# A change to a kernel

A Trainium2 kernel in raw Bass. Each change is traced through the code before it is run; then its result is given, and at the end why.

## The inputs

From the reference program:

~~~python
kernel_name = 'mk_adj_ffn_d1_adj_r2_e4d03a'
~~~

The reference program's inputs, by name, type and shape:

~~~text
x: float32 [16, 512, 256]
adj: float32 [16, 512, 512]
L0_gnn_W1: float32 [512, 256]
L0_gnn_b1: float32 [512]
L0_gnn_gamma: float32 [512]
L0_gnn_beta: float32 [512]
L0_gnn_W2: float32 [256, 512]
L0_gnn_b2: float32 [256]
L0_ffn_weight: float32 [256, 256]
~~~

## The kernel

This version passes the check below. Parts that the changes do not touch are left out, as marked.

~~~python
import concourse.bass as bass
from concourse import mybir
from concourse.alu_op_type import AluOpType as ALU
from contextlib import ExitStack
def adjacency_gnn_then_fp8_ffn(nc, x, adj, W1, b1, gamma, beta, W2, b2, ffn_w, out):
    FP32, FP16, BF16, U32 = mybir.dt.float32, mybir.dt.float16, mybir.dt.bfloat16, mybir.dt.uint32
    ACT = mybir.ActivationFunctionType
    AX = mybir.AxisListType
    ALL_REDUCE_MAX = bass.bass_isa.ReduceOp.max
    PART = 128
    G, C, D = x.shape
    F = W1.shape[0]
    TILES = C // PART
    DT = D // PART
    FT = F // PART
    assert (TILES, DT, FT) == (4, 2, 4) and G % 2 == 0 and G >= 6 and W2.shape == (D, F) and ffn_w.shape == (D, D)
    PAIRS = TILES // 2
    EPS = 1e-5
    FP8_MAX = 448.0
    AMAX_FLOOR = 1e-12
    SMALLEST = 1.2e-38
    M_SCALE = 64.0
    Z_DOWN = 1.0 / 16.0
    Z_SCALE = M_SCALE * Z_DOWN
    W_SCALE = 256.0
    X_DOWN = 1.0 / 16.0
    X_SCALE = W_SCALE * X_DOWN
    EXPONENT = 0x7F800000
    WEIGHT_FLOOR = 1e-30
    ROUND_FLOOR = 1.5 * 2.0 ** -6
    ROUND_SCALE = float(2 ** 20 - 1)
    W_PAD = 4
    U_STRIDE = D + 2
    x_dram = x.rearrange("g (p k) d -> g p k d", k=TILES)
    adj_dram = adj.rearrange("g (p k) e -> g p k e", k=TILES)
    out_dram = out.rearrange("g (p k) d -> g p k d", k=TILES)
    edge_w_dram = adj[:, 0, :]
    with ExitStack() as ctx:
        def sb(name, shape, dt):
            return ctx.enter_context(nc.sbuf_tensor(name, shape, dt))
        rows = sb("rows", [PART, 240], FP32)
        taken = [0]
        def small(*shape):
            size = 1
            for s in shape:
                size *= s
            at, taken[0] = taken[0], taken[0] + size
            part = rows[:, at:at + size]
            return part if len(shape) == 1 else part.rearrange("p (a b) -> p a b", b=shape[1])
        def sem(name):
            return ctx.enter_context(nc.semaphore(name))
        x1 = sb("x1", [PART, G, TILES, D], FP32)
# ... lines 53 to 55 left out
        w2_hi = sb("w2_hi", [PART, FT, D], FP16)
        w2_lo = sb("w2_lo", [PART, FT, D], FP16)
# ... lines 58 to 61 left out
        beta_col = sb("beta_col", [PART, FT], FP32)
        ident = sb("ident", [PART, PART], FP32)
# ... lines 64 to 69 left out
        adj_in = sb("adj_in", [PART, TILES, C], FP32)
        H = [sb(f"H{p}", [PART, TILES, C], FP16) for p in range(2)]
        HT = [sb(f"HT{p}", [PART, TILES, C], FP16) for p in range(2)]
        u = sb("u", [PART, TILES, D], FP32)
        u_hi = sb("u_hi", [PART, TILES, U_STRIDE], FP16)
        u_lo = sb("u_lo", [PART, TILES, D], FP16)
        m_hi = sb("m_hi", [PART, TILES, D], FP16)
        m_lo = sb("m_lo", [PART, TILES, D], FP16)
# ... lines 78 to 94 left out
        count64 = small(TILES)
        binv64 = small(TILES)
# ... lines 97 to 117 left out
        w_amax = small(4)
# ... lines 119 to 122 left out
        w_mul = small(4)
        dinv_mul = small(2)
        bias_mul = small(1)
        bias_col = small(DT)
# ... lines 127 to 131 left out
        w2T_raw = setup[:, 3072:4096].rearrange("p (k d) -> p k d", k=FT)
        w2g_raw = setup[:, 4096:5120].rearrange("p (k d) -> p k d", k=FT)
        edge_rows = setup[:, 5120:5632]
# ... lines 135 to 140 left out
        ffn_raw = setup[:, 7168:7680]
# ... lines 142 to 145 left out
        q_nat = [HT[p][:, 0:2, :].rearrange("p a b -> p (a b)").bitcast(BF16) for p in range(2)]
        qT = [HT[p][:, 2:4, :].bitcast(BF16) for p in range(2)]
        bank = [ctx.enter_context(nc.psum_tensor(f"bank{i}", [PART, 512], FP32)) for i in range(8)]
        p_banks = [bank[0], bank[1], bank[2], bank[0]]
        p2_banks = [bank[1], bank[2], bank[0], bank[1]]
        o_banks = [bank[2], bank[0], bank[1], bank[2]]
        t_banks = [bank[3], bank[4], bank[5], bank[3]]
# ... lines 153 to 159 left out
        x_in, adj_fetched = sem("x_in"), sem("adj_fetched")
        w1_in, w2_in, ffn_in, edge_in, vec_in = sem("w1_in"), sem("w2_in"), sem("ffn_in"), sem("edge_in"), sem("vec_in")
        ident_zero, ident_done, consts_done, ident16_done = sem("ident_zero"), sem("ident_done"), sem("consts_done"), sem("ident16_done")
        edge_rows_zero, edge_rows_T, setup_vec = sem("edge_rows_zero"), sem("edge_rows_T"), sem("setup_vec")
        w1_T, w2_T, bias_T = sem("w1_T"), sem("w2_T"), sem("bias_T")
        w1T_copied, w2T_copied = sem("w1T_copied"), sem("w2T_copied")
        amax_rows, amax_all, scales_done = sem("amax_rows"), sem("amax_all"), sem("scales_done")
        w2g_done, bias_col_psum, bias_col_done, bias_out = sem("w2g_done"), sem("bias_col_psum"), sem("bias_col_done"), sem("bias_out")
        w1_hi_done, w2_hi_done, weights_done, edge_w_done, bias_done = (
            sem("w1_hi_done"), sem("w2_hi_done"), sem("weights_done"), sem("edge_w_done"), sem("bias_done"))
# ... lines 170 to 174 left out
        H_done, HT_psum, HT_done, edge_w_copied = sem("H_done"), sem("HT_psum"), sem("HT_done"), sem("edge_w_copied")
        p_psum, binv_done, m_hi_done, m_lo_done = sem("p_psum"), sem("binv_done"), sem("m_hi_done"), sem("m_lo_done")
        z_psum, z_hi_done, z_lo_done = sem("z_psum"), sem("z_hi_done"), sem("z_lo_done")
        d_psum, dve_chain = sem("d_psum"), sem("dve_chain")
# ... lines 179 to 191 left out
        def wait(eng, semaphore, count):
            if isinstance(count, int) and count <= 0:
                return
            eng.wait_ge(semaphore, count)
        def run_steps(eng, step):
            for n in range(3):
                step(n, n % 2, n)
            with eng.Fori(3, G - 2, 2) as n:
                step(n, 1, None)
                step(n + 1, 0, None)
            for n in range(G - 1, G + 2):
                step(n, n % 2, n)
        def run_ffn_steps(eng, step):
            for n in range(2):
                step(n, n % 2, n)
            with eng.Fori(2, G - 3, 2) as n:
                step(n, 0, None)
                step(n + 1, 1, None)
            for n in range(G - 2, G + 2):
                step(n, n % 2, n)
        def first_order(at):
            if at == 1:
                return ((True, (0, 1, 2, 3)), (False, (0, 1, 2, 3)))
            return ((True, (0, 1, 2)), (False, (0, 1, 2)), (True, (3,)), (False, (3,)))
        def live(at, g_ahead):
            return at is None or 0 <= at + g_ahead < G
        @block.sync
        def _(sp):
            sp.dma_start(x1[:, 0, :, :], x_dram[0]).then_inc(x_in, 16)
            sp.dma_start(adj_in[:, :, :], adj_dram[0]).then_inc(adj_fetched, 16)
            sp.dma_start(w1_raw, W1.rearrange("(k p) d -> p k d", p=PART)).then_inc(w1_in, 16)
            sp.dma_start(w2_raw, W2.rearrange("(k p) f -> p k f", p=PART)).then_inc(w2_in, 16)
            sp.dma_start(ffn_raw.rearrange("p (k d) -> p k d", k=DT), ffn_w.rearrange("(k p) d -> p k d", p=PART)).then_inc(ffn_in, 16)
            def fetch(g):
                wait(sp, x_in, 16 * g)
                sp.dma_start(x1[:, bass.ds(g, 1), :, :], x_dram[bass.ds(g, 1)].rearrange("g p k d -> p g k d")).then_inc(x_in, 16)
                wait(sp, H_done, g)
                sp.dma_start(adj_in[:, :, :], adj_dram[bass.ds(g, 1)].rearrange("g p k e -> p (g k) e")).then_inc(adj_fetched, 16)
            with sp.Fori(1, G) as g:
                fetch(g)
            with sp.Fori(0, G) as g:
                sp.wait_ge(y_done, (g + 1) * PAIRS)
                sp.dma_start(out_dram[bass.ds(g, 1)].rearrange("g p k d -> p g k d"), x1[:, bass.ds(g, 1), :, :]).then_inc(out_stored, 16)
            sp.wait_ge(out_stored, 16 * G)
        @block.gpsimd
        def _(pool):
# ... lines 238 to 247 left out
            def x_inverse_std(g):
                pool.wait_ge(x_moments, g + 1)
                nc.gpsimd.tensor_tensor(x_var[:, :], x_mv[:, :, 1], eps_col[:, :], ALU.add).then_inc(x_var_done, 1)
                pool.wait_ge(x_var_done, g + 1)
                nc.gpsimd.tensor_tensor(x_rstd[:, :], x_var[:, :], minus_half[:, :], ALU.pow).then_inc(x_rstd_done, 1)
            def u_low(g):
                pool.wait_ge(u_hi_done, g + 1)
                wait(pool, p_psum, TILES * g)
                nc.gpsimd.tensor_tensor(u_lo[:, :, :], u[:, :, :], u_hi[:, :, 0:D], ALU.subtract).then_inc(u_lo_done, 1)
            def make_base(g):
                nc.gpsimd.tensor_tensor(u[:, :, :], u[:, :, :], b2_all[:, :].unsqueeze(1).to_broadcast([PART, TILES, D]), ALU.add).then_inc(base_half, 1)
                pool.wait_ge(base_half, g + 1)
                nc.gpsimd.tensor_tensor(pool_gate[:, :], eps_col[:, :], eps_col[:, :], ALU.add)
                base = x1[:, bass.ds(g, 1), :, :].rearrange("p g k d -> p (g k) d")
                nc.gpsimd.tensor_tensor(base, base, u[:, :, :], ALU.add).then_inc(base_done, 1)
            def fetch_edge_w(g):
                wait(pool, d_psum, g)
                nc.gpsimd.tensor_copy(edge_w_now[:, :, :], edge_w[:, :, bass.ds(g, 1), :].rearrange("p k g c -> p (k g) c")).then_inc(edge_w_copied, 1)
            def normalise_h(g):
                pool.wait_ge(sq_done, TILES * (g + 1))
                nc.gpsimd.tensor_tensor(h_var[:, :], h_sq[:, :], one_by_f[:, :], ALU.mult).then_inc(h_var_done, 1)
                pool.wait_ge(h_var_done, 2 * g + 1)
                nc.gpsimd.tensor_tensor(h_var[:, :], h_var[:, :], eps_col[:, :], ALU.add).then_inc(h_var_done, 1)
                pool.wait_ge(h_var_done, 2 * g + 2)
                nc.gpsimd.tensor_tensor(h_rstd[:, :], h_var[:, :], minus_half[:, :], ALU.pow).then_inc(h_rstd_done, 1)
                pool.wait_ge(h_rstd_done, g + 1)
                nc.gpsimd.tensor_tensor(h_shift[:, :], h_neg_mean[:, :], h_rstd[:, :], ALU.mult).then_inc(h_shift_done, 1)
                pool.wait_ge(h_shift_done, g + 1)
                nc.gpsimd.tensor_tensor(pool_gate[:, :], eps_col[:, :], eps_col[:, :], ALU.add)
                for t in (2, 3):
                    nc.gpsimd.tensor_scalar(h[:, t, :], h[:, t, :], h_rstd[:, t:t + 1], h_shift[:, t:t + 1], ALU.mult, ALU.add).then_inc(h_done_pool, 1)
            def v_inverse_std(g):
                pool.wait_ge(v_moments, g + 1)
                nc.gpsimd.tensor_tensor(v_var[:, :], v_mv[:, :, 1], eps_col[:, :], ALU.add).then_inc(v_var_done, 1)
                nc.gpsimd.tensor_scalar(v_neg_mean[:, :], v_mv[:, :, 0], -1.0, 0.0, ALU.mult, ALU.add).then_inc(v_var_done, 1)
                pool.wait_ge(v_var_done, 2 * (g + 1))
                nc.gpsimd.tensor_tensor(v_rstd[:, :], v_var[:, :], minus_half[:, :], ALU.pow).then_inc(v_rstd_done, 1)
                pool.wait_ge(v_rstd_done, g + 1)
                nc.gpsimd.tensor_tensor(v_shift[:, :], v_neg_mean[:, :], v_rstd[:, :], ALU.mult).then_inc(v_shift_done, 1)
# ... lines 287 to 295 left out
            def step(n, par, at):
# ... lines 297 to 303 left out
                if at == 0:
                    pool.wait_ge(w2T_copied, PAIRS)
                    nc.gpsimd.tensor_tensor(w2g_raw, w2T_raw, gamma_col[:, :].unsqueeze(2).to_broadcast([PART, FT, D]),
                                            ALU.mult).then_inc(w2g_done, 1)
                if live(at, 0):
                    normalise_h(n)
                if at == 0:
                    pool.wait_ge(amax_rows, 4)
                    nc.gpsimd.partition_all_reduce(w_amax_all[:, 1:4], w_amax[:, 1:4], PART, ALL_REDUCE_MAX).then_inc(amax_all, 1)
                    make_base(1)
                if live(at, -1):
                    v_inverse_std(n - 1)
            run_steps(pool, step)
            pool.wait_ge(row_amax_done, 1)
            nc.gpsimd.partition_all_reduce(ffn_scale[:, 1:2], ffn_scale[:, 0:1], PART, ALL_REDUCE_MAX).then_inc(all_amax_done, 1)
            def ffn_step(n, par, at):
                if live(at, 0):
                    pool.wait_ge(q_sum_done, n + 1)
                    wait(pool, qT_psum, n - 1)
                    nc.gpsimd.tensor_tensor(q_nat[par], q_sum[par], q_rounder[par], ALU.subtract).then_inc(q_done, 1)
            run_ffn_steps(pool, ffn_step)
        @block.scalar
        def _(act):
# ... lines 327 to 333 left out
            def u_high(g):
                act.wait_ge(u_done, TILES * (g + 1))
                wait(act, p_psum, TILES * g)
                nc.scalar.activation(u_hi[:, :, 0:D], u[:, :, :], ACT.Copy).then_inc(u_hi_done, 1)
# ... lines 338 to 341 left out
            def step(n, par, at):
                for is_m, tiles in first_order(at):
                    for j in tiles:
                        if is_m and live(at, 0):
                            act.wait_ge(binv_done, TILES * n + j + 1)
                            nc.scalar.activation(m_hi[:, j, :], p_banks[j][:, 0:D], ACT.Copy, scale=binv64[:, j:j + 1]).then_inc(m_hi_done, 1)
                        if not is_m and live(at, -1):
                            act.wait_ge(hT_psum, TILES * (n - 1) + j + 1)
                            nc.scalar.activation(hT_hi[:, j, :], t_banks[j][:, :], ACT.Copy).then_inc(hT_hi_done, 1)
                if at == 0:
                    act.wait_ge(scales_done, 1)
                    for k in range(DT):
                        nc.scalar.activation(w1_hi[:, k, :], w1T_raw[:, k, :], ACT.Copy, scale=w_mul[:, 0:1]).then_inc(w1_hi_done, 1)
                if at == 1:
                    act.wait_ge(scales_done, 2)
                    nc.scalar.activation(w2_hi[:, :, :], w2g_raw, ACT.Copy, scale=w_mul[:, 1:2]).then_inc(w2_hi_done, 1)
                if live(at, 0):
                    for k in range(DT):
                        act.wait_ge(z_psum, DT * n + k + 1)
                        nc.scalar.activation(z_hi[:, k, :], z_banks[k][:, :], ACT.Copy, scale=Z_DOWN).then_inc(z_hi_done, 1)
                if at == 0:
                    for q in range(PAIRS):
# ... lines 364 to 382 left out
                for is_m, t in ((True, 0), (True, 1), (False, 0), (True, 2), (False, 1), (True, 3), (False, 2), (False, 3)):
                    if (is_m, t) == (False, 0) and live(at, 0):
                        act.wait_ge(mean_done, n + 1)
                    if is_m and live(at, -1):
                        act.wait_ge(p2_psum, TILES * (n - 1) + t + 1)
                        nc.scalar.activation(m_hi[:, t, :], p2_banks[t][:, 0:D], ACT.Copy, scale=binv[1 - par][:, t:t + 1]).then_inc(m2_hi_done, 1)
                    if not is_m and live(at, 0):
                        nc.scalar.activation(squares[t], h[:, t, :], ACT.Square, bias=h_neg_mean[:, t:t + 1],
                                             accum_out=h_sq[:, t:t + 1]).then_inc(sq_done, 1)
                if live(at, 0):
                    act.wait_ge(h_shift_done, n + 1)
                    for t in range(2):
                        nc.scalar.activation(h[:, t, :], h[:, t, :], ACT.Identity,
                                             bias=h_shift[:, t:t + 1], scale=h_rstd[:, t:t + 1]).then_inc(h_done, 1)
            run_steps(act, step)
            act.wait_ge(ffn_scales_done, 1)
            def magnitude(g, par, first):
                if not first:
                    act.wait_ge(q_rounder_done, g - 1)
                nc.scalar.activation(q_abs[par], v[:, bass.ds(g, 1), :, :].rearrange("p g k d -> p (g k d)"), ACT.Abs,
                                     scale=ffn_scale[:, 4:5]).then_inc(q_abs_done, 1)
            magnitude(0, 0, True)
            magnitude(1, 1, True)
            def ffn_step(n, par, at):
                if live(at, 2):
                    magnitude(n + 2, par, False)
                if live(at, 0):
                    act.wait_ge(qT_psum, n + 1)
                    wait(act, y_psum, PAIRS * (n - 1))
                    nc.scalar.activation(qT[par], qT_banks[par][:, :].bitcast(BF16).rearrange("p (k c) -> p k c", k=DT),
                                         ACT.Copy).then_inc(qT_done, 1)
            run_ffn_steps(act, ffn_step)
        @block.vector
        def _(dve):
            chain = [0]
            def link(ins, k=1):
                chain[0] += k
                ins.then_inc(setup_vec, 1)
                dve.wait_ge(setup_vec, chain[0])
# ... lines 422 to 427 left out
            def x_statistics(g):
                dve.wait_ge(x_in, 16 * (g + 1))
                nc.vector.memset(dve_gate[:, 0:1], 0.0)
                for t in range(TILES):
                    nc.vector.bn_stats(x_six[:, t, :], x1[:, bass.ds(g, 1), t, :].rearrange("p g d -> p (g d)")).then_inc(x_six_done, 1)
                dve.wait_ge(x_six_done, TILES * (g + 1))
                nc.vector.memset(dve_gate[:, 1:2], 0.0)
                for t in range(TILES):
                    ins = nc.vector.bn_aggr(x_mv[:, t, :], x_six[:, t, :])
                ins.then_inc(x_moments, 1)
            def make_u(g):
                dve.wait_ge(x_rstd_done, g + 1)
                wait(dve, base_done, g)
                for t in range(TILES):
                    nc.vector.tensor_scalar(u[:, t, :], x1[:, bass.ds(g, 1), t, :].rearrange("p g d -> p (g d)"),
                                            x_mv[:, t, 0:1], x_rstd[:, t:t + 1], ALU.subtract, ALU.mult).then_inc(u_done, 1)
            def make_mask(g, par):
                dve.wait_ge(adj_fetched, 16 * (g + 1))
                nc.vector.tensor_scalar(H[par][:, :, :], adj_in[:, :, :], 0.0, None, ALU.not_equal).then_inc(H_done, 1)
            x_statistics(0)
            make_u(0)
            make_mask(0, 0)
            dve.wait_ge(edge_rows_T, 1)
            edge_psum = bank[7][:, :].rearrange("p (k c) -> p k c", k=TILES)[:, :, 0:G]
            link(nc.vector.tensor_copy(edge_cols, edge_psum))
            nc.vector.tensor_copy(edge_w[:, :, :, 0], edge_cols).then_inc(edge_w_done, 1)
            dve.wait_ge(edge_w_done, 1)
            link(nc.vector.tensor_tensor(edge_rest, edge_cols, edge_w[:, :, :, 0], ALU.subtract))
            nc.vector.tensor_copy(edge_w[:, :, :, 1], edge_rest).then_inc(edge_w_done, 1)
            dve.wait_ge(edge_w_done, 2)
            link(nc.vector.tensor_tensor(edge_rest2, edge_rest, edge_w[:, :, :, 1], ALU.subtract))
            nc.vector.tensor_copy(edge_w[:, :, :, 2], edge_rest2).then_inc(edge_w_done, 1)
            dve.wait_ge(w1_in, 16)
            nc.vector.tensor_reduce(w_amax[:, 0:1], w1_raw, AX.XY, ALU.max, apply_absolute_value=True).then_inc(amax_rows, 1)
            x_statistics(1)
            def scale_w1():
                dve.wait_ge(amax_all, 1)
                link(nc.vector.tensor_scalar(w_safe[:, 0:1], w_amax_all[:, 0:1], WEIGHT_FLOOR, None, ALU.max))
                link(nc.vector.tensor_scalar(w_pow2[:, 0:1].bitcast(U32), w_safe[:, 0:1].bitcast(U32), EXPONENT, None, ALU.bitwise_and))
                link(nc.vector.reciprocal(w_inv[:, 0:1], w_pow2[:, 0:1]))
                nc.vector.tensor_scalar(w_mul[:, 0:1], w_inv[:, 0:1], W_SCALE, None, ALU.mult).then_inc(scales_done, 1)
                link(nc.vector.tensor_scalar(dinv_mul[:, 0:1], w_pow2[:, 0:1], 1.0 / (Z_SCALE * W_SCALE), None, ALU.mult))
            def magnitudes():
                dve.wait_ge(w2g_done, 1)
                nc.vector.tensor_reduce(w_amax[:, 1:2], w2g_raw, AX.XY, ALU.max, apply_absolute_value=True).then_inc(amax_rows, 1)
                dve.wait_ge(ffn_in, 16)
                nc.vector.tensor_reduce(w_amax[:, 3:4], ffn_raw, AX.X, ALU.max, apply_absolute_value=True).then_inc(amax_rows, 1)
                link(nc.vector.tensor_reduce(w_amax[:, 2:3], bias_col[:, :], AX.X, ALU.max, apply_absolute_value=True))
                nc.vector.tensor_scalar(w_amax[:, 2:3], w_amax[:, 2:3], 1.0 / F, None, ALU.mult).then_inc(amax_rows, 1)
            def scale_w2():
                dve.wait_ge(amax_all, 2)
                link(nc.vector.tensor_tensor(w_safe[:, 1:2], w_amax_all[:, 1:2], w_amax_all[:, 2:3], ALU.max))
                link(nc.vector.tensor_scalar(w_safe[:, 1:2], w_safe[:, 1:2], WEIGHT_FLOOR, None, ALU.max))
                link(nc.vector.tensor_scalar(w_pow2[:, 1:2].bitcast(U32), w_safe[:, 1:2].bitcast(U32), EXPONENT, None, ALU.bitwise_and))
                link(nc.vector.reciprocal(w_inv[:, 1:2], w_pow2[:, 1:2]))
                nc.vector.tensor_scalar(w_mul[:, 1:2], w_inv[:, 1:2], W_SCALE, None, ALU.mult).then_inc(scales_done, 1)
                nc.vector.tensor_scalar(bias_mul[:, :], w_inv[:, 1:2], X_SCALE, None, ALU.mult)
                link(nc.vector.tensor_scalar(dinv_mul[:, 1:2], w_pow2[:, 1:2], 1.0 / X_SCALE, None, ALU.mult))
                nc.vector.tensor_scalar(dinv2[0][:, :], dinv[:, :], dinv_mul[:, 1:2], None, ALU.mult).then_inc(dinv2_done, 1)
                link(nc.vector.tensor_scalar(bias_f, bias_f, bias_mul[:, :], None, ALU.mult))
                link(nc.vector.tensor_copy(bias_hi_f, bias_f))
                link(nc.vector.tensor_tensor(bias_lo_f, bias_f, bias_hi_f, ALU.subtract))
                for q in range(PAIRS):
                    nc.vector.tensor_copy(bias_row[0:1, q, :], bias_hi_f[0:1, :]).then_inc(bias_done, 1)
                    nc.vector.tensor_copy(bias_row[32:33, q, :], bias_lo_f[32:33, :]).then_inc(bias_done, 1)
            def round_ffn_weight():
                link(nc.vector.tensor_scalar(w_safe[:, 3:4], w_amax_all[:, 3:4], AMAX_FLOOR, None, ALU.max))
                link(nc.vector.reciprocal(w_inv[:, 3:4], w_safe[:, 3:4]))
                link(nc.vector.tensor_scalar(w_mul[:, 3:4], w_inv[:, 3:4], FP8_MAX, None, ALU.mult))
                link(nc.vector.reciprocal(ffn_scale[:, 6:7], w_mul[:, 3:4]))
                link(nc.vector.tensor_scalar(wq_in, ffn_raw, w_mul[:, 3:4], None, ALU.mult))
                link(nc.vector.scalar_tensor_tensor(wq_rounder, wq_in, -1.0, wq_in, ALU.mult, ALU.max))
                link(nc.vector.tensor_scalar(wq_rounder, wq_rounder, ROUND_FLOOR, ROUND_SCALE, ALU.max, ALU.mult))
                link(nc.vector.tensor_tensor(wq_sum, wq_in, wq_rounder, ALU.add))
                link(nc.vector.tensor_tensor(wq[:, :, :].rearrange("p k d -> p (k d)"), wq_sum, wq_rounder, ALU.subtract))
            def step(n, par, at):
                def maskT_out(j):
                    dve.wait_ge(HT_psum, 2 * n + j + 1)
                    nc.vector.tensor_copy(HT[par][:, 2 * j:2 * j + 2, :].rearrange("p a c -> p (a c)"),
                                          ht_banks[j][:, :].bitcast(FP16)).then_inc(HT_done, 1)
                def m_low(j):
                    dve.wait_ge(m_hi_done, TILES * n + j + 1)
                    nc.vector.scalar_tensor_tensor(m_lo[:, j, :], p_banks[j][:, 0:D], binv64[:, j:j + 1], m_hi[:, j, :],
                                                   ALU.mult, ALU.subtract).then_inc(m_lo_done, 1)
                def h_low(t):
                    dve.wait_ge(hT_hi_done, TILES * (n - 1) + t + 1)
                    nc.vector.tensor_tensor(hT_lo[:, t, :], t_banks[t][:, :], hT_hi[:, t, :], ALU.subtract).then_inc(hT_lo_done, 1)
                def invert_count(j):
                    dve.wait_ge(p_psum, TILES * n + j + 1)
                    nc.vector.tensor_scalar(count64[:, j:j + 1], p_banks[j][:, D:D + 1], 1.0, 1.0 / M_SCALE, ALU.max, ALU.mult).then_inc(dve_chain, 1)
                    dve.wait_ge(dve_chain, 5 * n + j + 1)
                    nc.vector.reciprocal(binv64[:, j:j + 1], count64[:, j:j + 1]).then_inc(binv_done, 1)
                m_before_h = ((maskT_out, 0), (invert_count, 0), (invert_count, 1), (m_low, 0), (invert_count, 2), (m_low, 1), (m_low, 2))
                h_before_m = ((h_low, 0), (h_low, 1))
                m_last = ((invert_count, 3), (maskT_out, 1), (m_low, 3))
                h_last = ((h_low, 2), (h_low, 3))
                order = m_before_h + m_last + h_before_m + h_last if at == 1 else m_before_h + h_before_m + m_last + h_last
                for work, j in order:
                    if at == 1 and (work, j) == (h_low, 0):
                        scale_w2()
                    if live(at, -1 if work is h_low else 0):
                        work(j)
                if at == 0:
                    scale_w1()
                if at == 1:
                    dve.wait_ge(w2_hi_done, 1)
                    nc.vector.scalar_tensor_tensor(w2_lo[:, :, :], w2g_raw, w_mul[:, 1:2], w2_hi[:, :, :],
                                                   ALU.mult, ALU.subtract).then_inc(weights_done, 1)
                if at == G:
                    round_ffn_weight()
                if live(at, 0):
# ... lines 539 to 544 left out
                    for t in range(TILES):
                        ins = nc.vector.bn_aggr(v_mv[:, t, :], v_six[:, t, :])
                    ins.then_inc(v_moments, 1)
                if live(at, 1) and at != 0:
                    x_statistics(n + 1)
                if at == 0:
                    for k in range(DT):
                        dve.wait_ge(w1_hi_done, k + 1)
                        nc.vector.scalar_tensor_tensor(w1_lo[:, k, :], w1T_raw[:, k, :], w_mul[:, 0:1], w1_hi[:, k, :],
                                                       ALU.mult, ALU.subtract).then_inc(weights_done, 1)
                if live(at, 0):
                    for k in range(DT):
                        dve.wait_ge(z_hi_done, DT * n + k + 1)
                        nc.vector.scalar_tensor_tensor(z_lo[:, k, :], z_banks[k][:, :], Z_DOWN, z_hi[:, k, :],
                                                       ALU.mult, ALU.subtract).then_inc(z_lo_done, 1)
                if live(at, 1):
                    make_u(n + 1)
                if live(at, 0):
                    dve.wait_ge(d_psum, n + 1)
                    nc.vector.tensor_reduce(deg[:, :], d_bank[:, 0:TILES * W_PAD].rearrange("p (k c) -> p k c", c=W_PAD), AX.X, ALU.add).then_inc(deg_steps, 1)
                    dve.wait_ge(deg_steps, 4 * n + 1)
                    nc.vector.tensor_scalar(deg_pos[:, :], deg[:, :], 0.0, None, ALU.is_gt)
# ... lines 567 to 584 left out
                if live(at, 0):
                    dve.wait_ge(dinv1_done, n + 1)
                    if at == 0:
                        dve.wait_ge(vec_in, 64)
                    for t in range(TILES):
                        if at == 0 and t == 2:
                            dve.wait_ge(bias_col_psum, 1)
                            nc.vector.tensor_copy(bias_col[:, :], bank[0][:, 0:DT]).then_inc(bias_col_done, 1)
                        dve.wait_ge(a_psum, TILES * n + t + 1)
                        nc.vector.scalar_tensor_tensor(h[:, t, :], a_banks[t][:, :], dinv1[:, t:t + 1], b1_all[:, :],
                                                       ALU.mult, ALU.add).then_inc(a_done, 1)
                    dve.wait_ge(relu_done, TILES * (n + 1))
                    nc.vector.tensor_scalar(h_neg_mean[:, :], h_sum[:, :], -1.0 / F, None, ALU.mult).then_inc(mean_done, 1)
                if live(at, -1):
                    for t in range(TILES):
                        dve.wait_ge(m2_hi_done, TILES * (n - 1) + t + 1)
                        nc.vector.scalar_tensor_tensor(m_lo[:, t, :], p2_banks[t][:, 0:D], binv[1 - par][:, t:t + 1], m_hi[:, t, :],
                                                       ALU.mult, ALU.subtract).then_inc(m2_lo_done, 1)
                if live(at, 1):
                    make_mask(n + 1, 1 - par)
                if at == 0:
                    dve.wait_ge(bias_T, 1)
                    nc.vector.tensor_copy(bias_f, bank[0][:, D:2 * D]).then_inc(bias_out, 1)
                    magnitudes()
                if live(at, -1):
                    dve.wait_ge(base_done, n)
                    dve.wait_ge(dinv2_done, n)
# ... lines 612 to 632 left out
            def rounder(g, par):
                dve.wait_ge(q_abs_done, g + 1)
                nc.vector.tensor_scalar(q_rounder[par], q_abs[par], ROUND_FLOOR, ROUND_SCALE, ALU.max, ALU.mult).then_inc(q_rounder_done, 1)
# ... lines 636 to 652 left out
        def _(pe):
            pe.wait_ge(ident_done, 1)
            pe.wait_ge(edge_in, 16)
            for k in range(TILES):
                ins = nc.tensor.transpose(bank[7][:, PART * k:PART * (k + 1)], edge_rows[:, PART * k:PART * (k + 1)], ident[:, :])
            ins.then_inc(edge_rows_T, 1)
            pe.wait_ge(w1_in, 16)
            for k in range(DT):
# ... lines 661 to 665 left out
            def step(n, par, at):
                mask, maskT, old_mask, old_maskT = H[par], HT[par], H[1 - par], HT[1 - par]
                if live(at, 0):
                    pe.wait_ge(H_done, n + 1)
                    wait(pe, deg_steps, 4 * n - 3)
                    if at == 0:
                        pe.wait_ge(edge_w_done, 3)
                    for j in range(2):
                        for e in range(2):
                            for t in range(TILES):
# ... lines 676 to 680 left out
                    if at == 1:
                        pe.wait_ge(bias_out, 1)
                def edge_sums(j):
                    if j < 3:
                        wait(pe, x1_done, TILES * (n - 2) + j + 2)
                    else:
                        pe.wait_ge(m_lo_done, TILES * n + 1)
                    for k in range(TILES):
                        nc.tensor.matmul(p_banks[j][:, 0:D + 1], mask[:, k, PART * j:PART * (j + 1)], u_hi[:, k, 0:D + 1],
                                         start=(k == 0), stop=False)
                        ins = nc.tensor.matmul(p_banks[j][:, 0:D], mask[:, k, PART * j:PART * (j + 1)], u_lo[:, k, :],
                                               start=False, stop=(k == TILES - 1))
                    ins.then_inc(p_psum, 1)
                def transpose_h(t):
                    pe.wait_ge((h_done, h_done_pool)[t // 2], 2 * (n - 1) + t % 2 + 1)
                    if t == 3:
                        pe.wait_ge(hT_lo_done, TILES * (n - 1) + 1)
                    for k in range(FT):
                        ins = nc.tensor.transpose(t_banks[t][:, PART * k:PART * (k + 1)], h[:, t, PART * k:PART * (k + 1)], ident[:, :])
                    ins.then_inc(hT_psum, 1)
# ... lines 701 to 755 left out
                if live(at, 0):
                    if at == 0:
                        pe.wait_ge(weights_done, DT)
                    pe.wait_ge(z_lo_done, DT * (n + 1))
                    for t in range(TILES):
                        if at == 0 and t == 2:
                            pe.wait_ge(vec_in, 64)
                            pe.wait_ge(w2T_copied, PAIRS)
                            pe.wait_ge(m_lo_done, TILES)
                            for o in range(DT):
                                for f in range(FT):
                                    ins = nc.tensor.matmul(bank[0][:, o:o + 1], w2T_raw[:, f, PART * o:PART * (o + 1)], beta_col[:, f:f + 1],
                                                           start=(f == 0), stop=(f == FT - 1))
                            ins.then_inc(bias_col_psum, 1)
                        if at == 0 and t == 3:
                            pe.wait_ge(bias_col_done, 1)
                            for o in range(DT):
                                ins = nc.tensor.matmul(bank[0][:, D + PART * o:D + PART * (o + 1)], bias_col[:, o:o + 1].to_broadcast([PART, PART]),
                                                       ident[:, :], start=True, stop=True)
                            ins.then_inc(bias_T, 1)
                        if t in (1, 2):
                            wait(pe, xw_lo_done, PAIRS * (n - 1) + t)
                        if t == 3:
                            pe.wait_ge(a_done, TILES * n + 1)
# ... lines 780 to 782 left out
                            nc.tensor.matmul(a_banks[t][:, :], hi, w1_lo[:, k, :], start=False, stop=False)
                            ins = nc.tensor.matmul(a_banks[t][:, :], lo, w1_hi[:, k, :], start=False, stop=(k == DT - 1))
                        ins.then_inc(a_psum, 1)
                if live(at, -1):
                    pe.wait_ge(xw_lo_done, PAIRS * n)
                    for j in range(TILES):
                        if j < 3:
# ... lines 790 to 819 left out
            def transpose_q(g, par):
                pe.wait_ge(q_done, g + 1)
                for k in range(DT):
                    for t in range(TILES):
                        ins = nc.tensor.transpose(qT_banks[par][:, :].bitcast(BF16)[:, C * k + PART * t:C * k + PART * (t + 1)],
                                                  q_nat[par][:, D * t + PART * k:D * t + PART * (k + 1)], ident_bf[:, :])
                ins.then_inc(qT_psum, 1)
            def ffn_step(n, par, at):
                if live(at, 0):
                    transpose_q(n, par)
                    pe.wait_ge(qT_done, n + 1)
                    for q in range(PAIRS):
                        wait(pe, y_done, PAIRS * (n - 2) + q + 1)
                        for tt in range(2):
                            t = 2 * q + tt
                            for k in range(DT):
                                ins = nc.tensor.matmul(y_banks[par][q][:, D * tt:D * (tt + 1)], qT[par][:, k, PART * t:PART * (t + 1)], wq[:, k, :],
                                                       start=(k == 0), stop=(k == DT - 1))
                        ins.then_inc(y_psum, 1)
            pe.wait_ge(x1_done, TILES * G)
            run_ffn_steps(pe, ffn_step)
_INS = ["x", "adj", "L0_gnn_W1", "L0_gnn_b1", "L0_gnn_gamma", "L0_gnn_beta", "L0_gnn_W2", "L0_gnn_b2", "L0_ffn_weight"]
def kernel(**inputs):
# ... lines 843 to 848 left out
    for name in _INS:
        a = _np.ascontiguousarray(inputs[name])
        arrays[f"in_{name}_dram"] = a
        args.append(nc.dram_tensor(f"in_{name}_dram", a.shape, _mybir.dt.from_np(a.dtype), kind="ExternalInput").ap())
    shape = arrays["in_x_dram"].shape
    args.append(nc.dram_tensor("out_0_dram", shape, _mybir.dt.float32, kind="ExternalOutput").ap())
# ... lines 855 to 858 left out
~~~

## The check

Each version is built for the chip and then run in the instruction-level simulator with its race detector on. The run must end, and the outputs must be finite and agree with the reference within bounds. A version can fail by a data race, a semaphore race, a deadlock, NaN or inf, wrong values, a read of memory that it has not written, or a refusal by the build. The simulator fills memory that was never written with NaN and refuses most reads of bytes that still belong to an earlier tile.

## Change 1, to the kernel above

~~~diff
--- before.py
+++ after.py
@@ -146,7 +146,8 @@
         q_nat = [HT[p][:, 0:2, :].rearrange("p a b -> p (a b)").bitcast(BF16) for p in range(2)]
         qT = [HT[p][:, 2:4, :].bitcast(BF16) for p in range(2)]
         bank = [ctx.enter_context(nc.psum_tensor(f"bank{i}", [PART, 512], FP32)) for i in range(8)]
-        p_banks = [bank[0], bank[1], bank[2], bank[0]]
+        def p_bank(j, at):
+            return bank[7] if (j, at) == (3, 1) else bank[j % 3]
         p2_banks = [bank[1], bank[2], bank[0], bank[1]]
         o_banks = [bank[2], bank[0], bank[1], bank[2]]
         t_banks = [bank[3], bank[4], bank[5], bank[3]]
@@ -217,18 +218,22 @@
             return at is None or 0 <= at + g_ahead < G
         @block.sync
         def _(sp):
-            sp.dma_start(x1[:, 0, :, :], x_dram[0]).then_inc(x_in, 16)
-            sp.dma_start(adj_in[:, :, :], adj_dram[0]).then_inc(adj_fetched, 16)
+            def fetch_x(g):
+                wait(sp, x_in, 16 * g)
+                sp.dma_start(x1[:, bass.ds(g, 1), :, :], x_dram[bass.ds(g, 1)].rearrange("g p k d -> p g k d")).then_inc(x_in, 16)
+            def fetch_adj(g):
+                wait(sp, H_done, g)
+                sp.dma_start(adj_in[:, :, :], adj_dram[bass.ds(g, 1)].rearrange("g p k e -> p (g k) e")).then_inc(adj_fetched, 16)
+            fetch_x(0)
+            fetch_adj(0)
             sp.dma_start(w1_raw, W1.rearrange("(k p) d -> p k d", p=PART)).then_inc(w1_in, 16)
+            fetch_x(1)
             sp.dma_start(w2_raw, W2.rearrange("(k p) f -> p k f", p=PART)).then_inc(w2_in, 16)
             sp.dma_start(ffn_raw.rearrange("p (k d) -> p k d", k=DT), ffn_w.rearrange("(k p) d -> p k d", p=PART)).then_inc(ffn_in, 16)
-            def fetch(g):
-                wait(sp, x_in, 16 * g)
-                sp.dma_start(x1[:, bass.ds(g, 1), :, :], x_dram[bass.ds(g, 1)].rearrange("g p k d -> p g k d")).then_inc(x_in, 16)
-                wait(sp, H_done, g)
-                sp.dma_start(adj_in[:, :, :], adj_dram[bass.ds(g, 1)].rearrange("g p k e -> p (g k) e")).then_inc(adj_fetched, 16)
-            with sp.Fori(1, G) as g:
-                fetch(g)
+            with sp.Fori(1, G - 1) as g:
+                fetch_adj(g)
+                fetch_x(g + 1)
+            fetch_adj(G - 1)
             with sp.Fori(0, G) as g:
                 sp.wait_ge(y_done, (g + 1) * PAIRS)
                 sp.dma_start(out_dram[bass.ds(g, 1)].rearrange("g p k d -> p g k d"), x1[:, bass.ds(g, 1), :, :]).then_inc(out_stored, 16)
@@ -305,11 +310,11 @@
                     pool.wait_ge(w2T_copied, PAIRS)
                     nc.gpsimd.tensor_tensor(w2g_raw, w2T_raw, gamma_col[:, :].unsqueeze(2).to_broadcast([PART, FT, D]),
                                             ALU.mult).then_inc(w2g_done, 1)
-                if live(at, 0):
-                    normalise_h(n)
-                if at == 0:
                     pool.wait_ge(amax_rows, 4)
                     nc.gpsimd.partition_all_reduce(w_amax_all[:, 1:4], w_amax[:, 1:4], PART, ALL_REDUCE_MAX).then_inc(amax_all, 1)
+                if live(at, 0):
+                    normalise_h(n)
+                if at == 0:
                     make_base(1)
                 if live(at, -1):
                     v_inverse_std(n - 1)
@@ -344,7 +349,7 @@
                     for j in tiles:
                         if is_m and live(at, 0):
                             act.wait_ge(binv_done, TILES * n + j + 1)
-                            nc.scalar.activation(m_hi[:, j, :], p_banks[j][:, 0:D], ACT.Copy, scale=binv64[:, j:j + 1]).then_inc(m_hi_done, 1)
+                            nc.scalar.activation(m_hi[:, j, :], p_bank(j, at)[:, 0:D], ACT.Copy, scale=binv64[:, j:j + 1]).then_inc(m_hi_done, 1)
                         if not is_m and live(at, -1):
                             act.wait_ge(hT_psum, TILES * (n - 1) + j + 1)
                             nc.scalar.activation(hT_hi[:, j, :], t_banks[j][:, :], ACT.Copy).then_inc(hT_hi_done, 1)
@@ -352,9 +357,6 @@
                     act.wait_ge(scales_done, 1)
                     for k in range(DT):
                         nc.scalar.activation(w1_hi[:, k, :], w1T_raw[:, k, :], ACT.Copy, scale=w_mul[:, 0:1]).then_inc(w1_hi_done, 1)
-                if at == 1:
-                    act.wait_ge(scales_done, 2)
-                    nc.scalar.activation(w2_hi[:, :, :], w2g_raw, ACT.Copy, scale=w_mul[:, 1:2]).then_inc(w2_hi_done, 1)
                 if live(at, 0):
                     for k in range(DT):
                         act.wait_ge(z_psum, DT * n + k + 1)
@@ -389,6 +391,9 @@
                     if not is_m and live(at, 0):
                         nc.scalar.activation(squares[t], h[:, t, :], ACT.Square, bias=h_neg_mean[:, t:t + 1],
                                              accum_out=h_sq[:, t:t + 1]).then_inc(sq_done, 1)
+                if at == 0:
+                    act.wait_ge(scales_done, 2)
+                    nc.scalar.activation(w2_hi[:, :, :], w2g_raw, ACT.Copy, scale=w_mul[:, 1:2]).then_inc(w2_hi_done, 1)
                 if live(at, 0):
                     act.wait_ge(h_shift_done, n + 1)
                     for t in range(2):
@@ -448,7 +453,7 @@
             make_u(0)
             make_mask(0, 0)
             dve.wait_ge(edge_rows_T, 1)
-            edge_psum = bank[7][:, :].rearrange("p (k c) -> p k c", k=TILES)[:, :, 0:G]
+            edge_psum = bank[2][:, :].rearrange("p (k c) -> p k c", k=TILES)[:, :, 0:G]
             link(nc.vector.tensor_copy(edge_cols, edge_psum))
             nc.vector.tensor_copy(edge_w[:, :, :, 0], edge_cols).then_inc(edge_w_done, 1)
             dve.wait_ge(edge_w_done, 1)
@@ -459,7 +464,6 @@
             nc.vector.tensor_copy(edge_w[:, :, :, 2], edge_rest2).then_inc(edge_w_done, 1)
             dve.wait_ge(w1_in, 16)
             nc.vector.tensor_reduce(w_amax[:, 0:1], w1_raw, AX.XY, ALU.max, apply_absolute_value=True).then_inc(amax_rows, 1)
-            x_statistics(1)
             def scale_w1():
                 dve.wait_ge(amax_all, 1)
                 link(nc.vector.tensor_scalar(w_safe[:, 0:1], w_amax_all[:, 0:1], WEIGHT_FLOOR, None, ALU.max))
@@ -470,8 +474,7 @@
             def magnitudes():
                 dve.wait_ge(w2g_done, 1)
                 nc.vector.tensor_reduce(w_amax[:, 1:2], w2g_raw, AX.XY, ALU.max, apply_absolute_value=True).then_inc(amax_rows, 1)
-                dve.wait_ge(ffn_in, 16)
-                nc.vector.tensor_reduce(w_amax[:, 3:4], ffn_raw, AX.X, ALU.max, apply_absolute_value=True).then_inc(amax_rows, 1)
+                dve.wait_ge(bias_col_done, 1)
                 link(nc.vector.tensor_reduce(w_amax[:, 2:3], bias_col[:, :], AX.X, ALU.max, apply_absolute_value=True))
                 nc.vector.tensor_scalar(w_amax[:, 2:3], w_amax[:, 2:3], 1.0 / F, None, ALU.mult).then_inc(amax_rows, 1)
             def scale_w2():
@@ -507,32 +510,26 @@
                                           ht_banks[j][:, :].bitcast(FP16)).then_inc(HT_done, 1)
                 def m_low(j):
                     dve.wait_ge(m_hi_done, TILES * n + j + 1)
-                    nc.vector.scalar_tensor_tensor(m_lo[:, j, :], p_banks[j][:, 0:D], binv64[:, j:j + 1], m_hi[:, j, :],
+                    nc.vector.scalar_tensor_tensor(m_lo[:, j, :], p_bank(j, at)[:, 0:D], binv64[:, j:j + 1], m_hi[:, j, :],
                                                    ALU.mult, ALU.subtract).then_inc(m_lo_done, 1)
                 def h_low(t):
                     dve.wait_ge(hT_hi_done, TILES * (n - 1) + t + 1)
                     nc.vector.tensor_tensor(hT_lo[:, t, :], t_banks[t][:, :], hT_hi[:, t, :], ALU.subtract).then_inc(hT_lo_done, 1)
                 def invert_count(j):
                     dve.wait_ge(p_psum, TILES * n + j + 1)
-                    nc.vector.tensor_scalar(count64[:, j:j + 1], p_banks[j][:, D:D + 1], 1.0, 1.0 / M_SCALE, ALU.max, ALU.mult).then_inc(dve_chain, 1)
+                    nc.vector.tensor_scalar(count64[:, j:j + 1], p_bank(j, at)[:, D:D + 1], 1.0, 1.0 / M_SCALE, ALU.max, ALU.mult).then_inc(dve_chain, 1)
                     dve.wait_ge(dve_chain, 5 * n + j + 1)
                     nc.vector.reciprocal(binv64[:, j:j + 1], count64[:, j:j + 1]).then_inc(binv_done, 1)
                 m_before_h = ((maskT_out, 0), (invert_count, 0), (invert_count, 1), (m_low, 0), (invert_count, 2), (m_low, 1), (m_low, 2))
                 h_before_m = ((h_low, 0), (h_low, 1))
-                m_last = ((invert_count, 3), (maskT_out, 1), (m_low, 3))
+                m_last = ((maskT_out, 1), (invert_count, 3), (m_low, 3))
                 h_last = ((h_low, 2), (h_low, 3))
                 order = m_before_h + m_last + h_before_m + h_last if at == 1 else m_before_h + h_before_m + m_last + h_last
                 for work, j in order:
-                    if at == 1 and (work, j) == (h_low, 0):
-                        scale_w2()
                     if live(at, -1 if work is h_low else 0):
                         work(j)
                 if at == 0:
                     scale_w1()
-                if at == 1:
-                    dve.wait_ge(w2_hi_done, 1)
-                    nc.vector.scalar_tensor_tensor(w2_lo[:, :, :], w2g_raw, w_mul[:, 1:2], w2_hi[:, :, :],
-                                                   ALU.mult, ALU.subtract).then_inc(weights_done, 1)
                 if at == G:
                     round_ffn_weight()
                 if live(at, 0):
@@ -545,9 +542,11 @@
                     for t in range(TILES):
                         ins = nc.vector.bn_aggr(v_mv[:, t, :], v_six[:, t, :])
                     ins.then_inc(v_moments, 1)
-                if live(at, 1) and at != 0:
+                if live(at, 1):
                     x_statistics(n + 1)
                 if at == 0:
+                    dve.wait_ge(ffn_in, 16)
+                    nc.vector.tensor_reduce(w_amax[:, 3:4], ffn_raw, AX.X, ALU.max, apply_absolute_value=True).then_inc(amax_rows, 1)
                     for k in range(DT):
                         dve.wait_ge(w1_hi_done, k + 1)
                         nc.vector.scalar_tensor_tensor(w1_lo[:, k, :], w1T_raw[:, k, :], w_mul[:, 0:1], w1_hi[:, k, :],
@@ -559,6 +558,8 @@
                                                        ALU.mult, ALU.subtract).then_inc(z_lo_done, 1)
                 if live(at, 1):
                     make_u(n + 1)
+                if at == 0:
+                    make_mask(1, 1)
                 if live(at, 0):
                     dve.wait_ge(d_psum, n + 1)
                     nc.vector.tensor_reduce(deg[:, :], d_bank[:, 0:TILES * W_PAD].rearrange("p (k c) -> p k c", c=W_PAD), AX.X, ALU.add).then_inc(deg_steps, 1)
@@ -587,25 +588,30 @@
                     if at == 0:
                         dve.wait_ge(vec_in, 64)
                     for t in range(TILES):
-                        if at == 0 and t == 2:
-                            dve.wait_ge(bias_col_psum, 1)
-                            nc.vector.tensor_copy(bias_col[:, :], bank[0][:, 0:DT]).then_inc(bias_col_done, 1)
                         dve.wait_ge(a_psum, TILES * n + t + 1)
                         nc.vector.scalar_tensor_tensor(h[:, t, :], a_banks[t][:, :], dinv1[:, t:t + 1], b1_all[:, :],
                                                        ALU.mult, ALU.add).then_inc(a_done, 1)
                     dve.wait_ge(relu_done, TILES * (n + 1))
                     nc.vector.tensor_scalar(h_neg_mean[:, :], h_sum[:, :], -1.0 / F, None, ALU.mult).then_inc(mean_done, 1)
+                if at == 0:
+                    dve.wait_ge(bias_col_psum, 1)
+                    nc.vector.tensor_copy(bias_col[:, :], bank[0][:, 0:DT]).then_inc(bias_col_done, 1)
                 if live(at, -1):
                     for t in range(TILES):
                         dve.wait_ge(m2_hi_done, TILES * (n - 1) + t + 1)
                         nc.vector.scalar_tensor_tensor(m_lo[:, t, :], p2_banks[t][:, 0:D], binv[1 - par][:, t:t + 1], m_hi[:, t, :],
                                                        ALU.mult, ALU.subtract).then_inc(m2_lo_done, 1)
-                if live(at, 1):
+                if live(at, 1) and at != 0:
                     make_mask(n + 1, 1 - par)
                 if at == 0:
+                    magnitudes()
                     dve.wait_ge(bias_T, 1)
                     nc.vector.tensor_copy(bias_f, bank[0][:, D:2 * D]).then_inc(bias_out, 1)
-                    magnitudes()
+                    dve.wait_ge(bias_out, 1)
+                    scale_w2()
+                    dve.wait_ge(w2_hi_done, 1)
+                    nc.vector.scalar_tensor_tensor(w2_lo[:, :, :], w2g_raw, w_mul[:, 1:2], w2_hi[:, :, :],
+                                                   ALU.mult, ALU.subtract).then_inc(weights_done, 1)
                 if live(at, -1):
                     dve.wait_ge(base_done, n)
                     dve.wait_ge(dinv2_done, n)
@@ -654,7 +660,7 @@
             pe.wait_ge(ident_done, 1)
             pe.wait_ge(edge_in, 16)
             for k in range(TILES):
-                ins = nc.tensor.transpose(bank[7][:, PART * k:PART * (k + 1)], edge_rows[:, PART * k:PART * (k + 1)], ident[:, :])
+                ins = nc.tensor.transpose(bank[2][:, PART * k:PART * (k + 1)], edge_rows[:, PART * k:PART * (k + 1)], ident[:, :])
             ins.then_inc(edge_rows_T, 1)
             pe.wait_ge(w1_in, 16)
             for k in range(DT):
@@ -668,8 +674,6 @@
                 if live(at, 0):
                     pe.wait_ge(H_done, n + 1)
                     wait(pe, deg_steps, 4 * n - 3)
-                    if at == 0:
-                        pe.wait_ge(edge_w_done, 3)
                     for j in range(2):
                         for e in range(2):
                             for t in range(TILES):
@@ -681,14 +685,18 @@
                     if at == 1:
                         pe.wait_ge(bias_out, 1)
                 def edge_sums(j):
+                    if at == 0 and j == 2:
+                        pe.wait_ge(edge_w_done, 3)
                     if j < 3:
                         wait(pe, x1_done, TILES * (n - 2) + j + 2)
+                    elif at == 1:
+                        pe.wait_ge(HT_done, 2 * (n + 1))
                     else:
                         pe.wait_ge(m_lo_done, TILES * n + 1)
                     for k in range(TILES):
-                        nc.tensor.matmul(p_banks[j][:, 0:D + 1], mask[:, k, PART * j:PART * (j + 1)], u_hi[:, k, 0:D + 1],
+                        nc.tensor.matmul(p_bank(j, at)[:, 0:D + 1], mask[:, k, PART * j:PART * (j + 1)], u_hi[:, k, 0:D + 1],
                                          start=(k == 0), stop=False)
-                        ins = nc.tensor.matmul(p_banks[j][:, 0:D], mask[:, k, PART * j:PART * (j + 1)], u_lo[:, k, :],
+                        ins = nc.tensor.matmul(p_bank(j, at)[:, 0:D], mask[:, k, PART * j:PART * (j + 1)], u_lo[:, k, :],
                                                start=False, stop=(k == TILES - 1))
                     ins.then_inc(p_psum, 1)
                 def transpose_h(t):
@@ -758,21 +766,6 @@
                         pe.wait_ge(weights_done, DT)
                     pe.wait_ge(z_lo_done, DT * (n + 1))
                     for t in range(TILES):
-                        if at == 0 and t == 2:
-                            pe.wait_ge(vec_in, 64)
-                            pe.wait_ge(w2T_copied, PAIRS)
-                            pe.wait_ge(m_lo_done, TILES)
-                            for o in range(DT):
-                                for f in range(FT):
-                                    ins = nc.tensor.matmul(bank[0][:, o:o + 1], w2T_raw[:, f, PART * o:PART * (o + 1)], beta_col[:, f:f + 1],
-                                                           start=(f == 0), stop=(f == FT - 1))
-                            ins.then_inc(bias_col_psum, 1)
-                        if at == 0 and t == 3:
-                            pe.wait_ge(bias_col_done, 1)
-                            for o in range(DT):
-                                ins = nc.tensor.matmul(bank[0][:, D + PART * o:D + PART * (o + 1)], bias_col[:, o:o + 1].to_broadcast([PART, PART]),
-                                                       ident[:, :], start=True, stop=True)
-                            ins.then_inc(bias_T, 1)
                         if t in (1, 2):
                             wait(pe, xw_lo_done, PAIRS * (n - 1) + t)
                         if t == 3:
@@ -783,6 +776,19 @@
                             nc.tensor.matmul(a_banks[t][:, :], hi, w1_lo[:, k, :], start=False, stop=False)
                             ins = nc.tensor.matmul(a_banks[t][:, :], lo, w1_hi[:, k, :], start=False, stop=(k == DT - 1))
                         ins.then_inc(a_psum, 1)
+                if at == 0:
+                    pe.wait_ge(vec_in, 64)
+                    pe.wait_ge(w2T_copied, PAIRS)
+                    for o in range(DT):
+                        for f in range(FT):
+                            ins = nc.tensor.matmul(bank[0][:, o:o + 1], w2T_raw[:, f, PART * o:PART * (o + 1)], beta_col[:, f:f + 1],
+                                                   start=(f == 0), stop=(f == FT - 1))
+                    ins.then_inc(bias_col_psum, 1)
+                    pe.wait_ge(bias_col_done, 1)
+                    for o in range(DT):
+                        ins = nc.tensor.matmul(bank[0][:, D + PART * o:D + PART * (o + 1)], bias_col[:, o:o + 1].to_broadcast([PART, PART]),
+                                               ident[:, :], start=True, stop=True)
+                    ins.then_inc(bias_T, 1)
                 if live(at, -1):
                     pe.wait_ge(xw_lo_done, PAIRS * n)
                     for j in range(TILES):
~~~

### Trace

1. Hunks in order.
   - `p_bank(j, at)` replaces `p_banks`; only (3, 1) moves, from bank[0] to bank[7].
   - SP splits the fetch into `fetch_x` and `fetch_adj`, with x one graph ahead (`x_in`, `H_done`, `adj_fetched`).
   - Pool puts the second all-reduce (`amax_rows` 4, `amax_all` 2) before `normalise_h(0)`.
   - ACT reads `p_bank`, and moves `w2_hi` from step 1 to step 0, after the squares.
   - DVE takes `edge_psum` from bank[2].
   - DVE moves `x_statistics(1)`, the ffn amax, `make_mask(1, 1)`, the `bias_col` copy, `magnitudes`, `scale_w2` and `w2_lo`, and swaps `m_last`.
   - PE sends the edge transpose to bank[2], delays `edge_w_done` to `edge_sums(2)`, waits `HT_done` for (3, 1), and puts the bias matmuls after all `a` matmuls without `m_lo_done`.

2. Does `p_bank` agree on all engines? `run_steps` passes at = 0, 1, 2 for the first trips, None in the loop, then G-1 and on. PE, ACT and DVE take the same `at`, so j = 3 is bank[7] in step 1 on all three and bank[0] in steps 0, 2, 3 and later. The widths 0:257 fit 512 columns.

3. SP by hand. `fetch_x(0)` and `fetch_adj(0)` have count 0, so `wait` returns. `fetch_x(1)` waits `x_in` 16. Loop g = 1: `fetch_adj(1)` waits `H_done` 1, `fetch_x(2)` waits `x_in` 32. Last loop trip g = G-2 loads x G-1; then `fetch_adj(G-1)` waits `H_done` G-1. Every graph is fetched once. Only one x DMA and one adj DMA are in flight, so 16(g+1) cannot be met by a later DMA's partial increments, the hazard of shared semaphores in the Trainium skill's DMA page.

4. Can SP starve DVE? Step n needs x n+1, issued after `H_done` n, that is mask n-1, made in step n-2 (earlier for the first). Step 0 needs x 1, issued before any adj wait beyond 0. Mask n+1 needs `fetch_adj(n+1)`, which needs `H_done` n+1, mask n, already made. No cycle.

5. Is `adj_in` overwritten too early? `fetch_adj(2)` waits `H_done` 2, which `make_mask(1, 1)` raises at completion of its read. The mask waits `adj_fetched` 32. `H[1]` in step 0 has no live old mask in the printed lines: the `live(at, -1)` work is absent. Moving the mask ahead of the degree work overwrites nothing shown.

6. `x_statistics(1)` now follows `scale_w1`, which waits `amax_all` 1. Could Pool wait for `x_moments` 2 before producing it? The instruction for `amax_all` 1 is in left-out Pool lines. `amax_rows` 1 is raised before step 0. Its place relative to `x_inverse_std(1)` is not printed, so a small risk of a deadlock remains and no cycle is shown.

7. Counts of `amax_rows`: W1 gives 1, ffn in step 0 gives 2, w2g gives 3, bias gives 4. All come from DVE in order. Pool waits 4 and reads columns 1:4, all written. A wait for 1 is still met first by column 0.

8. Does Pool's earlier wait for 4 form a cycle? DVE reaches `magnitudes` after `a_psum` 4, `relu_done` 4, `mean_done`, `bias_col_psum` 1 and `w2g_done` 1. Pool raises `w2g_done` before its wait. PE raises `bias_col_psum` after the `a` matmuls, whose t = 3 wait `a_done` 1 is met. None of these printed waits needs `normalise_h(0)`. Then `amax_all` 2 releases `scale_w2`.

9. ACT in step 0: the squares wait `mean_done` 1, then `scales_done` 2, then `h_shift_done` 1. DVE raises `scales_done` 2 in `scale_w2`, needing `bias_T` from PE, which needs `bias_col_done` 1; DVE gives that right after the mean. `w2_hi_done` releases DVE, and Pool gets its `sq_done` 4 from ACT's earlier squares. The ring closes without a cycle.

10. `bias_col`: the copy raises `bias_col_done` 1; DVE waits for it before the reduce, and PE before its matmul. `bias_f` is written with `bias_out`, and `dve.wait_ge(bias_out, 1)` stands before the in-place scale. Both same-engine reads after writes have the semaphore the Trainium skill's vector-engine page asks for.

11. Bank[0] in step 0 after removal of `m_lo_done` 4: who orders the last reads of p 3? PE passed `z_lo_done` 2. DVE writes z_lo after `m_low(3)`, and the z_lo operation waits on ACT's z_hi. The vector queue is in order. ACT's read of p 3 precedes `m_low(3)` by `m_hi_done` 4. The bank is free. PE's second bias matmul follows `bias_col_done`, so DVE is not reading bank[0]; DVE's later read waits `bias_T`. Step 1 waits `bias_out` before its edge sums. Each bias group completes before the next `start`, so cleared bits harm no partial sum.

12. Could `squares[t]` lie in bank[0], colliding with the bias work? Its definition is left out. In steady steps squares interleave with `p2_banks`, which cover banks 0 to 2 and are still read, so those banks are an implausible scratch.

13. Bank[2] for the edge transposes: DVE reads it under `edge_rows_T` 1 before `edge_w_done` 1; `edge_sums(2)` waits 3 before writing bank[2]. Sums 0 and 1 use banks 0 and 1. The W1 transposes' banks are left out, so a clash there can be neither shown nor excluded. Does PE need edge_w earlier? The degree operand is `edge_w_now`, guarded by `edge_w_copied` on Pool; those PE lines are left out.

14. Bank[7] in step 1: `edge_sums(3)` waits `HT_done` 2(1+1) = 4, both mask transposes copied out. With the old `m_last`, DVE would block in `invert_count(3)` on `p_psum` 8 before `maskT_out(1)`, while PE needed `HT_done` 4. The new order puts `maskT_out(1)` first, and its `HT_psum` 4 comes from the transposes that open PE's step, ahead of the sums. No deadlock. The earlier step-0 tenants were cleared by `deg_steps` 1 and the DVE work before it. The next tenant after p 3 is printed nowhere, and whether a z or a degree bank would be safe depends on left-out order.

15. `scale_w2` in step 0 needs `dinv` for `dinv2[0]`; the degree chain of step 0 runs before the `dinv1_done` wait. `dinv2_done` is still raised first for g = 0. `weights_done` reaches 2 from w1_lo before PE's wait for DT, and 3 from w2_lo afterwards. `w2_lo` waits `w2_hi_done`, and w2g_raw is complete by `w2g_done`.

16. Weighing: no printed line fails. The riskiest new access is p 3 in bank[7] in step 1, closed against the mask transposes by `pe.wait_ge(HT_done, 2 * (n + 1))` together with the swapped `m_last`. What remains is unseen bank assignment and Pool's unseen order. A pass is the forecast, with a bank race or a deadlock as the smaller chances.

Verdict before the run: it passes the check (chance of passing: 82 in 100).

### Result

The version passed the check.

## Why change 1 passed

A near version failed with a data race:

~~~text
RaceCondition: Single-core race (core 0)
READ(rows) without proper synchronization with prior op WRITE(rows) which is DVE instruction #79, but this READ is only synchronized with DVE instructions through #77.
Prior Instruction I-1087 : DVE TensorCopy wait:S[bias_col_psum]>=1 out=[dt.float32@rows_set+223:[[240, 128], [1, 2]]] in=[dt.float32@bank0_set:[[512, 128], [1, 2]]]  update:S[bias_col_done]++1
Current Instruction I-1090 : DVE TensorReduce out=[dt.float32@rows_set+198:[[240, 128], [1, 1]]] in=[dt.float32@rows_set+223:[[240, 128], [1, 2]]] op=AluOpType.max axis=AxisListType.X apply_absolute_value=True  update:S[setup_vec]++1
~~~

From that version to this one:

~~~diff
--- before.py
+++ after.py
@@ -475,4 +475,5 @@
                 dve.wait_ge(w2g_done, 1)
                 nc.vector.tensor_reduce(w_amax[:, 1:2], w2g_raw, AX.XY, ALU.max, apply_absolute_value=True).then_inc(amax_rows, 1)
+                dve.wait_ge(bias_col_done, 1)
                 link(nc.vector.tensor_reduce(w_amax[:, 2:3], bias_col[:, :], AX.X, ALU.max, apply_absolute_value=True))
                 nc.vector.tensor_scalar(w_amax[:, 2:3], w_amax[:, 2:3], 1.0 / F, None, ALU.mult).then_inc(amax_rows, 1)
@@ -522,5 +523,5 @@
                 m_before_h = ((maskT_out, 0), (invert_count, 0), (invert_count, 1), (m_low, 0), (invert_count, 2), (m_low, 1), (m_low, 2))
                 h_before_m = ((h_low, 0), (h_low, 1))
-                m_last = ((invert_count, 3), (maskT_out, 1), (m_low, 3))
+                m_last = ((maskT_out, 1), (invert_count, 3), (m_low, 3))
                 h_last = ((h_low, 2), (h_low, 3))
                 order = m_before_h + m_last + h_before_m + h_last if at == 1 else m_before_h + h_before_m + m_last + h_last
@@ -607,4 +608,5 @@
                     dve.wait_ge(bias_T, 1)
                     nc.vector.tensor_copy(bias_f, bank[0][:, D:2 * D]).then_inc(bias_out, 1)
+                    dve.wait_ge(bias_out, 1)
                     scale_w2()
                     dve.wait_ge(w2_hi_done, 1)
~~~

The weakest place is the vector queue in step 0. The change puts `magnitudes()` ahead of `dve.wait_ge(bias_T, 1)`, so DVE writes `bias_col` and soon reduces it on the same engine. The new `dve.wait_ge(bias_col_done, 1)` makes DVE itself see the copy's completion before `tensor_reduce(w_amax[:, 2:3], bias_col[:, :], ...)`.

Without that line the near version failed. It also lacked the swap in `m_last` and the wait on `bias_out`, but the message names neither; by step 14, the old `m_last` would have deadlocked it in step 1 (inferred, since the race was reported instead). The message names the pair: I-1087, DVE instruction #79, writes two columns at `rows_set+223` and raises `bias_col_done`; I-1090 reads them while DVE is synchronized only through #77. The wait on `w2g_done` comes from Pool and does not cover the copy.

In the kernel before the change `magnitudes()` followed the wait for `bias_T`. PE raises `bias_T` only after `pe.wait_ge(bias_col_done, 1)`, which ordered the copy before the reduce.

The deciding rule comes from the message: queue order alone does not synchronize a DVE read with an earlier DVE write. The Trainium skill's vector-engine page agrees that the DRAIN does not make such a read safe. It also measured that one intervening DVE op removes the stale read, and here the reduce of `w2g_raw` intervenes, so harm from the near version on a chip is unclear (not run).

The trace in hindsight. Step 10 decided it: it pairs `bias_col_done` 1 with both the DVE reduce and the PE matmul. Recounted: `p_psum` 8 and `HT_done` 4 for tile 3 of step 1, `amax_rows` 4, `adj_fetched` 32, `z_lo_done` 2.

Step 10 did not say what had protected the reduce before the move, among other things the wait for `bias_T`.

Steps 6, 12, 13 and 14 rested on left-out lines: Pool's place for `amax_all` 1, the home of `squares`, the banks of the W1 transposes, the next tenant of bank[7]. Step 12's "implausible scratch" was a guess. The pass settles these doubts for the checked run in the simulator, not for the chip.

To carry over. When a DVE read is moved ahead of a cross-engine wait, check whether that wait was what indirectly ordered an earlier DVE write of the same bytes; if so, DVE needs another wait that covers the write, or an explicit drain.
